# A change to a kernel

A Trainium2 kernel in raw Bass. Each change is traced through the code before it is run; then its result is given, and at the end why.

## The inputs

From the reference program:

~~~python
kernel_name = 'mk_xattn_ffn_d1_seqx_r8_f188b9'
~~~

The reference program's inputs, by name, type and shape:

~~~text
x: float32 [8, 128, 256]
ctx_2048: float32 [8, 128, 256]
L0_xattn_time_decay: float32 [256]
L0_xattn_time_first: float32 [256]
L0_ffn_norm_w: float32 [256]
L0_ffn_gate_w: float32 [32, 256]
L0_ffn_w13: float32 [32, 256, 256]
L0_ffn_w2: float32 [32, 128, 256]
L0_ffn_shared_gate_w: float32 [256, 128]
L0_ffn_shared_up_w: float32 [256, 128]
L0_ffn_shared_down_w: float32 [128, 256]
~~~

## The kernel

This version passes the check below. Parts that the changes do not touch are left out, as marked.

~~~python
import concourse.bass as bass
from concourse import mybir
from contextlib import ExitStack
F32 = mybir.dt.float32
BF16 = mybir.dt.bfloat16
I32 = mybir.dt.int32
U32 = mybir.dt.uint32
ALU = mybir.AluOpType
ACT = mybir.ActivationFunctionType
AX = mybir.AxisListType
P = 128
B, T, C = 8, 128, 256
E, K, F = 32, 4, 128
CAP = 2 * B * T * K // E
HC = C // P
ROWS_E = B * T
LN_EPS, RMS_EPS = 1e-5, 1e-6
EXP_LN = 6
PICKS = B * T * K
RW = C + 2 * K
OUTSIDE = 16384
U_MAX = 60.0
POOL_SUMS = (1, 3, 6)
FIRST = 2
W2L = 4
W13L = 8
EARLY = 8
XB = 6
AHEAD = 2
BITS = 16
SHARED_AFTER = 5
YB = 8
def xattn_moe(nc, x, ctx_in, time_decay, time_first, norm_w, gate_w, w13, w2, sh_gate, sh_up, sh_down, out):
    ctx = ExitStack()
    with ctx:
        def sb(name, shape, dt=F32):
            return ctx.enter_context(nc.sbuf_tensor(name, shape, dt))
        def sem(name):
            return ctx.enter_context(nc.semaphore(name))
        rows_in = nc.dram_tensor("rows_in", (E * ROWS_E, RW), F32, kind="Internal").ap()
        rows_out = nc.dram_tensor("rows_out", (PICKS, C), F32, kind="Internal").ap()
        last_rows = nc.dram_tensor("last_rows", (E, C), F32, kind="Internal").ap()
        x_all = sb("x_all", [P, B, C])
        v_all = sb("v_all", [P, B, C])
        base_all = sb("base_all", [P, B, C])
        gu_all = sb("gu_all", [P, 2, B, T])
        w_all = sb("w_all", [P, B, K])
        slot_all = sb("slot_all", [P, B, K], I32)
        tags = sb("tags", [P, B, 2 * K])
        beyond = sb("beyond", [P, B, K])
        fits = sb("fits", [P, B, K])
        last_all = sb("last_all", [P, B * K], I32)
        late_all = sb("late_all", [P, B * K], I32)
        halves = sb("halves", [P, E])
        bit = sb("bit", [P, E])
        big = sb("big", [P, E // BITS], I32)
        slot_max = sb("slot_max", [P, 1])
# ... lines 58 to 62 left out
        iota_e = sb("iota_e", [P, E])
# ... lines 64 to 87 left out
        S = sb("S", [P, 2, 2, HC, T])
        ND = sb("ND", [P, 2, 2, HC, T])
        ln_den = sb("ln_den", [P, 2, HC, T])
        R0 = sb("R0", [P, 2, HC, T])
        DR = sb("DR", [P, 2, HC, T])
        R = sb("R", [P, 2, HC, T])
        Y = sb("Y", [P, 2, HC, T])
# ... lines 95 to 104 left out
        n_row = sb("n_row", [P, B, RW])
        hT = sb("hT", [P, 2, HC, T])
        top8 = sb("top8", [P, 2, 8])
        idx8 = sb("idx8", [P, 2, 8], U32)
        nmax = sb("nmax", [P, 2, 1])
        ew = sb("ew", [P, B, K])
        esum = sb("esum", [P, B])
        rsum = sb("rsum", [P, B])
        onehot = sb("onehot", [P, 2, K, E])
        mask = sb("mask", [P, B, E], BF16)
        slots = sb("slots", [P, 2, E])
        picked = sb("picked", [P, 2, K, E])
        last_idx = sb("last_idx", [P, 2], I32)
        late_row = sb("late_row", [P, C])
        w13_all = sb("w13_all", [P, E, HC, 2, F])
        w2_all = sb("w2_all", [P, E, C])
        xg = [sb(f"xg{q}", [P, 2, RW]) for q in range(XB)]
        own = sb("own", [P, E, 2, K])
        owned = sb("owned", [P, E, 2])
        pick_idx = sb("pick_idx", [P, E, 2], I32)
        xT = sb("xT", [P, 2, HC, CAP])
        zeros = xT[:, :, :, :].rearrange("p j h s -> p (j h s)")[:, 0:2 * RW]
        sg = sb("sg", [P, 2, CAP])
        act_t = sb("act_t", [P, 2, CAP])
        sg_all = sb("sg_all", [P, B, T])
        yo = [w13_all[:, e].rearrange("p h a f -> p (h a f)").rearrange("p (a c) -> p a c", a=2) for e in range(E)]
        G = w2_all[:, :, :].rearrange("p (b k) c -> p b k c", b=B)
        res = v_all
        part = x_all[:, 0:2 * (K - 1), :].rearrange("p (n k) c -> p n k c", n=2)
        pool_part = n_row[:, :, :].rearrange("p b c -> p (b c)")[:, 0:(K - 1) * C].rearrange("p (k c) -> p k c", k=K - 1)
        bank = [ctx.enter_context(nc.psum_tensor(f"bank{i}", [P, 512], F32)) for i in range(8)]
        XT = [bank[j][:, :].rearrange("p (a h t) -> p a h t", a=2, h=HC) for j in range(2)]
        YT = [bank[2 + j][:, 0:C] for j in range(2)]
        NT = [bank[4 + j][:, 0:C].rearrange("p (h t) -> p h t", h=HC) for j in range(2)]
        LG = bank[6][:, 0:E]
        PO = bank[6][:, 64:64 + E]
        TOT = bank[6][:, 128:128 + E]
        SGU = bank[7][:, 0:2 * T].rearrange("p (a t) -> p a t", a=2)
        GWT = bank[7][:, 320:320 + HC * E].rearrange("p (h e) -> p h e", h=HC)
        COLT = bank[7][:, 256:256 + 3 * HC]
        FX = [bank[j][:, :].rearrange("p (h s) -> p h s", h=HC) for j in range(2)]
        FG = [bank[2 + j][:, :].rearrange("p (a s) -> p a s", a=2) for j in range(2)]
        FY = [bank[4 + j][:, :].rearrange("p (a c) -> p a c", a=2) for j in range(2)]
        names = """colT_ready cols6_done x0_in x1_in v0_in v1_in col_in gw_in sh_in sdn_in zero_set consts ident_set tri_set
            st1_done mv1_done low_done ve1_done rstd1_done nb1_done decay_e tf_clamped cols_done decay_done gwT_ready gwT_done
            ek_ready ekv_ready xt_ready col0_done scan_done nd_done ln_ready r0_ready dr_done recip_done y_ready yt_ready x1_ready st2_done
            mv2_done ve2_done rs2_done nm2_done one_rs2_done nb2_done n_ready base_ready nt_ready hT_ready lg_ready
            top_ready idx_done expert_ready nmax_done ew_ready rsum_done w_done tagged onehot_done mask_ready
            pos_ready slots_done picked_done slot_ready own_done owned_done pick_ready fits_done last_all_done last_set slot_max_done slot_top_done overflow_done fixed pickno_ready
            gu_ready gu_done sh_s sh_a tot_ready big_done bit_set halves_done beyond_done sh_y sh_b f_xt f_x f_g f_s f_a f_y f_yo tail_part res_ready weighted pool_part_done pool_res_ready""".split()
        s = {n: sem(n) for n in names}
        scattered = [sem(f"scattered{b}") for b in range(B)]
        w13_in = [sem(f"w13_in{g}") for g in range(W13L)]
        w2_in = [sem(f"w2_in{g}") for g in range(W2L)]
        xg_in = [sem(f"xg_in{q}") for q in range(XB)]
        row_out = [sem(f"row_out{q}") for q in range(YB)]
        gathered = [sem(f"gathered{b}") for b in range(B + 1)]
        last_stored = sem("last_stored")
        zeroed = [sem(f"zeroed{a}") for a in range(2)]
        last_in = sem("last_in")
        late_out = sem("late_out")
        out_done = sem("out_done")
        pool_out_done = sem("pool_out_done")
        def run(stages):
            for n in range(min(lag for lag, _ in stages), B + max(lag for lag, _ in stages)):
                for lag, stage in stages:
                    if 0 <= n - lag < B:
                        stage(n - lag, (n - lag) % 2)
        block = ctx.enter_context(nc.Block())
        @block.sync
        def _(sp):
# ... lines 176 to 186 left out
            def load_w13(g):
                sp.dma_start(w13_all[:, g * n:(g + 1) * n].rearrange("p e h a f -> p (e h) (a f)"),
                             w13[g * n:(g + 1) * n].rearrange("e (h p) f -> p (e h) f", p=P)).then_inc(w13_in[g], 16)
            def load_w2(g):
                sp.dma_start(w2_all[:, g * m:(g + 1) * m, :], w2[g * m:(g + 1) * m].rearrange("e p c -> p e c"))\
                    .then_inc(w2_in[g], 16)
# ... lines 193 to 200 left out
                load_w13(g)
                if g % 2 == 0:
                    load_w2(g // 2)
            def load_rows(e):
                sp.dma_start(xg[e % XB][:, :, :],
                             rows_in[e * ROWS_E:e * ROWS_E + CAP, :].rearrange("(a p) c -> p a c", p=P))\
                    .then_inc(xg_in[e % XB], 16)
            for b in range(B):
                sp.wait_ge(scattered[b], 16 * K)
            for e in range(XB):
                load_rows(e)
            for e in range(E):
                if e + XB < E:
                    sp.wait_ge(s["f_xt"], e + 1)
                    sp.wait_ge(s["own_done"], e + 1)
                    load_rows(e + XB)
                if e % 2 == 0 and EARLY + e // 2 < W13L:
                    load_w13(EARLY + e // 2)
                    if (EARLY + e // 2) % 2 == 0:
                        load_w2((EARLY + e // 2) // 2)
            sp.wait_ge(s["f_yo"], E)
            sp.dma_start(last_rows.rearrange("(o e) c -> o e c", o=1),
                         w13_all[P - 1:P, :, 1].rearrange("p e a f -> p e (a f)")).then_inc(last_stored, 16)
            ov = out.rearrange("b t c -> t b c")
            for q in range(YB):
                sp.wait_ge(row_out[q], 32 * E // YB)
            sp.wait_ge(s["fixed"], 1)
            picks = rows_out.rearrange("(b p k) c -> b p k c", b=B, k=K)
            for b in range(B):
                for n, ks in enumerate((slice(0, K),) if b < B - 1 else (slice(0, K // 2), slice(K // 2, K))):
                    sp.dma_start(G[:, b, ks], picks[b, :, ks, :]).then_inc(gathered[b + n], 16)
            mine = [b for b in range(B) if b not in POOL_SUMS]
            for n, b in enumerate(mine):
                sp.wait_ge(s["res_ready"], n + 1)
                sp.dma_start(ov[:, b:b + 1, :], res[:, b:b + 1, :]).then_inc(out_done, 16)
            sp.wait_ge(out_done, 16 * len(mine))
            sp.wait_ge(last_stored, 16)
        @block.gpsimd
        def _(pool):
# ... lines 240 to 249 left out
                      allow_small_or_imprecise_dtypes=True).then_inc(s["consts"], 1)
            pool.iota(slot0[:, :], [[ROWS_E, E]], base=0, channel_multiplier=0,
                      allow_small_or_imprecise_dtypes=True).then_inc(s["consts"], 1)
            pool.iota(tags[:, :, K:2 * K], [[T * K, B], [1, K]], base=-OUTSIDE, channel_multiplier=K,
                      allow_small_or_imprecise_dtypes=True).then_inc(s["pickno_ready"], 1)
            pool.wait_ge(s["ident_set"], 1)
            pool.affine_select(out=ident[:, :], in_=ident[:, :], compare_op=ALU.not_equal, fill=1.0, base=0,
# ... lines 257 to 264 left out
                pool.tensor_scalar(odd, odd, float(1 << (1 << i)), None, ALU.mult).then_inc(s["bit_set"], 1)
# ... lines 266 to 271 left out
            def norm_scales(b, j):
                pool.wait_ge(s["ve2_done"], b + 1)
                pool.tensor_tensor(rs2[:, j, :], ve2[:, j, :], neg_half[:, 0:2], ALU.pow).then_inc(s["rs2_done"], 1)
            def scatter(b, j):
                pool.wait_ge(zeroed[0], 16 * E // 2)
                if b:
                    pool.wait_ge(zeroed[1], 16 * E // 2)
                pool.wait_ge(s["n_ready"], b + 1)
                pool.wait_ge(s["tagged"], b + 1)
                pool.wait_ge(s["slot_ready"], b + 1)
                for k in range(K):
                    pool.indirect_dma_start(rows_in, bass.IndirectOffsetOnAxis(ap=slot_all[:, b, k:k + 1], axis=0),
                                            n_row[:, b, :], None)\
                        .then_inc(scattered[b], 16)
            run([(2, norm_scales), (4, scatter)])
            pool.wait_ge(s["slot_max_done"], 1)
            pool.partition_all_reduce(slot_top[:, :], slot_max[:, :], P, bass.bass_isa.ReduceOp.max).then_inc(s["slot_top_done"], 1)
            def scatter_out(e, q):
                pool.wait_ge(s["f_yo"], e + 1)
                for a in range(2):
                    pool.indirect_dma_start(rows_out, bass.IndirectOffsetOnAxis(ap=pick_idx[:, e, a:a + 1], axis=0),
                                            yo[e][:, a, :], None, bounds_check=PICKS - 1, oob_is_err=False)\
                        .then_inc(row_out[q], 16)
            pool.wait_ge(s["overflow_done"], 1)
            pool.wait_ge(s["last_all_done"], 2)
            flag = pool.value_load(overflow[0:1, 0:1], min_val=0, max_val=1)
            for e in range(E):
                scatter_out(e, e % YB)
            with pool.If(flag != 0):
                pool.wait_ge(last_stored, 16)
                for m in range(B * K):
                    pool.tensor_copy(last_idx[:, 0:1], last_all[:, m:m + 1]).then_inc(s["last_set"], 1)
                    pool.tensor_copy(last_idx[:, 1:2], late_all[:, m:m + 1]).then_inc(s["last_set"], 1)
                    pool.wait_ge(s["last_set"], 2 * m + 2)
                    pool.indirect_dma_start(late_row[:, :], None, last_rows,
                                            bass.IndirectOffsetOnAxis(ap=last_idx[:, 0:1], axis=0),
                                            bounds_check=E - 1, oob_is_err=False).then_inc(last_in, 16)
                    pool.wait_ge(last_in, 16 * (m + 1))
                    pool.indirect_dma_start(rows_out, bass.IndirectOffsetOnAxis(ap=last_idx[:, 1:2], axis=0),
                                            late_row[:, :], None, bounds_check=PICKS - 1, oob_is_err=False)\
                        .then_inc(late_out, 16)
                    pool.wait_ge(late_out, 16 * (m + 1))
            pool.sem_inc(s["fixed"], 1)
            for n, b in enumerate(POOL_SUMS):
                for k in range(K):
                    src = base_all[:, b, :] if k == 0 else pool_part[:, k - 1, :]
                    dst = res[:, b, :] if k == K - 1 else pool_part[:, k, :]
                    pool.wait_ge(s["weighted"], K * n + k + 1)
                    if k:
                        pool.wait_ge(s["pool_part_done"], (K - 1) * n + k)
                    pool.tensor_tensor(dst, G[:, b, k, :], src, ALU.add)\
                        .then_inc(s["pool_res_ready" if k == K - 1 else "pool_part_done"], 1)
        @block.scalar
        def _(act):
            for m, vec in enumerate((time_decay, time_first, norm_w)):
# ... lines 327 to 343 left out
            def exp_k(b, j):
                act.wait_ge(s["nb1_done"], 1 if b < FIRST else 2)
                if b >= 2:
                    act.wait_ge(s["xt_ready"], b - 1)
                act.activation(ek[:, j, :], x_all[:, bass.ds(b, 1), :].rearrange("p o c -> p (o c)"), ACT.Exp,
                               bias=nb1[:, bass.ds(b, 1)], scale=rstd1[:, bass.ds(b, 1)]).then_inc(s["ek_ready"], 1)
# ... lines 350 to 371 left out
            def normed(b, j):
                act.wait_ge(s["nb2_done"], b + 1)
                act.activation(n_row[:, b, 0:C], x1[:, j, :], ACT.Identity, bias=nb2[:, j, 1:2],
                               scale=rs2[:, j, 1:2]).then_inc(s["n_ready"], 1)
            def base(b, j):
                act.wait_ge(s["one_rs2_done"], b + 1)
                act.activation(base_all[:, bass.ds(b, 1), :].rearrange("p o c -> p (o c)"), x1[:, j, :], ACT.Identity,
                               bias=nb2[:, j, 0:1], scale=one_rs2[:, j, :]).then_inc(s["base_ready"], 1)
            def normed_T(b, j):
                act.wait_ge(s["nt_ready"], b + 1)
                if b >= 2:
                    act.wait_ge(s["gu_ready"], b - 1)
                for h in range(HC):
                    act.activation(hT[:, j, h, :], NT[j][:, h, :], ACT.Copy, scale=nw[:, h:h + 1]).then_inc(s["hT_ready"], 1)
            def negative_max(b, j):
                act.wait_ge(s["top_ready"], b + 1)
                if b >= 2:
                    act.wait_ge(s["ew_ready"], b - 1)
                act.activation(nmax[:, j, :], top8[:, j, 0:1], ACT.Copy, scale=-1.0).then_inc(s["nmax_done"], 1)
            def pick_weights(b, j):
                act.wait_ge(s["nmax_done"], b + 1)
                act.activation(ew[:, b, :], top8[:, j, 0:K], ACT.Exp, bias=nmax[:, j, :],
                               accum_out=esum[:, b:b + 1]).then_inc(s["ew_ready"], 1)
            def tag_rows(b, j):
                act.wait_ge(s["expert_ready"], b + 1)
                act.activation(n_row[:, b, C:RW], tags[:, b, :], ACT.Copy).then_inc(s["tagged"], 1)
            def shared_to_sbuf(b, j):
                act.wait_ge(s["gu_ready"], b + 1)
                act.activation(gu_all[:, :, b, :], SGU, ACT.Copy).then_inc(s["gu_done"], 1)
            run([(-2, exp_k), (3, negative_max), (2, shifts), (2, normed), (3, pick_weights), (0, first_reciprocal),
                 (2, normed_T), (3, shared_to_sbuf), (3, tag_rows), (2, base)])
            act.wait_ge(s["gu_done"], B)
            act.activation(sg_all[:, :, :], gu_all[:, 0], ACT.Silu).then_inc(s["sh_s"], 1)
            def rows_to_sbuf(e, j):
                act.wait_ge(s["f_xt"], e + 1)
                for h in range(HC):
                    last = act.activation(xT[:, j, h, :], FX[j][:, h, :], ACT.Copy, scale=nw[:, h:h + 1])
                last.then_inc(s["f_x"], 1)
            def silu(e, j):
                act.wait_ge(s["f_g"], e + 1)
                act.activation(sg[:, j, :], FG[j][:, 0, :], ACT.Silu).then_inc(s["f_s"], 1)
            rows_to_sbuf(0, 0)
            for e in range(E):
                if e < E - 1:
                    rows_to_sbuf(e + 1, (e + 1) % 2)
                silu(e, e % 2)
            act.wait_ge(s["sh_b"], B // 2)
            act.wait_ge(s["w_done"], 1)
            for b in POOL_SUMS:
                act.wait_ge(gathered[b], 16)
                for k in range(K):
                    act.activation(G[:, b, k, :], G[:, b, k, :], ACT.Copy, scale=w_all[:, b, k:k + 1])\
                        .then_inc(s["weighted"], 1)
            ov = out.rearrange("b t c -> t b c")
            for n, b in enumerate(POOL_SUMS):
                act.wait_ge(s["pool_res_ready"], n + 1)
                act.dma_start(ov[:, b:b + 1, :], res[:, b:b + 1, :]).then_inc(pool_out_done, 16)
            act.wait_ge(pool_out_done, 16 * len(POOL_SUMS))
        @block.vector
        def _(dve):
            def first_shift(n, lo, hi):
                dve.wait_ge(s["mv1_done"], hi)
                dve.wait_ge(s["rstd1_done"], n + 1)
                dve.scalar_tensor_tensor(out=nb1[:, lo:hi], in0=mv1[:, lo:hi, 0], scalar=-1.0, in1=rstd1[:, lo:hi],
                                         op0=ALU.mult, op1=ALU.mult).then_inc(s["nb1_done"], 1)
# ... lines 437 to 457 left out
            def others_stats(b, j):
                if b == 0:
                    dve.wait_ge(s["x1_in"], 16)
                    first_stats(FIRST, B)
            def others_shift(b, j):
                if b == 0:
                    first_shift(1, FIRST, B)
            def times_v(b, j):
                if b in (0, FIRST):
                    dve.wait_ge(s["v1_in" if b else "v0_in"], 16)
                dve.wait_ge(s["ek_ready"], b + 1)
                dve.tensor_tensor(ekv[:, j, :], ek[:, j, :], v_all[:, b, :], ALU.mult).then_inc(s["ekv_ready"], 1)
# ... lines 470 to 500 left out
            def quotient(b, j):
                dve.wait_ge(s["recip_done"], b + 1)
                if b >= 2:
                    dve.wait_ge(s["yt_ready"], b - 1)
                dve.tensor_tensor(Y[:, j], ND[:, j, 1], R[:, j], ALU.mult).then_inc(s["y_ready"], 1)
            def residual(b, j):
                dve.wait_ge(s["yt_ready"], b + 1)
                if b >= 2:
                    dve.wait_ge(s["base_ready"], b - 1)
                dve.tensor_tensor(x1[:, j, :], YT[j], x_all[:, b, :], ALU.add).then_inc(s["x1_ready"], 1)
            def stats(b, j):
                dve.wait_ge(s["x1_ready"], b + 1)
                dve.bn_stats(st2[:, j, :], x1[:, j, :]).then_inc(s["st2_done"], 1)
# ... lines 514 to 531 left out
            def top_experts(b, j):
                dve.wait_ge(s["top_ready"], b + 1)
                dve.max_index(idx8[:, j, :], top8[:, j, :], LG).then_inc(s["idx_done"], 1)
            def expert_tags(b, j):
                dve.wait_ge(s["idx_done"], b + 1)
                dve.tensor_scalar(tags[:, b, 0:K], idx8[:, j, 0:K], 1.0, None, ALU.add).then_inc(s["expert_ready"], 1)
            def one_hot(b, j):
                dve.wait_ge(s["expert_ready"], b + 1)
                dve.tensor_tensor(onehot[:, j, :, :], iota_e[:, :].unsqueeze(1).to_broadcast([P, K, E]),
                                  tags[:, b, 0:K].unsqueeze(2).to_broadcast([P, K, E]), ALU.is_equal)\
                    .then_inc(s["onehot_done"], 1)
            def picks_mask(b, j):
                dve.wait_ge(s["onehot_done"], b + 1)
                with nc.allow_low_precision("zeros and ones"):
                    dve.tensor_reduce(mask[:, b, :], onehot[:, j, :, :].rearrange("p k e -> p e k"), AX.X, ALU.add)\
                        .then_inc(s["mask_ready"], 1)
            def next_slots(b, j):
                dve.wait_ge(s["pos_ready"], b + 1)
                dve.tensor_tensor(slots[:, j, :], PO, slot0[:, :], ALU.add).then_inc(s["slots_done"], 1)
            def picked_slots(b, j):
                dve.wait_ge(s["slots_done"], b + 1)
                dve.tensor_tensor(picked[:, j], onehot[:, j, :, :], slots[:, j, :].unsqueeze(1).to_broadcast([P, K, E]),
                                  ALU.mult).then_inc(s["picked_done"], 1)
            def slot_numbers(b, j):
                dve.wait_ge(s["picked_done"], b + 1)
                with nc.allow_low_precision("row numbers are whole numbers below 2^15"):
                    dve.tensor_reduce(slot_all[:, b, :], picked[:, j], AX.X, ALU.add).then_inc(s["slot_ready"], 1)
            run([(0, scan), (3, top_logits), (0, num_den), (3, top_experts), (1, newton_product), (3, expert_tags),
                 (1, newton_step), (3, one_hot), (1, quotient), (3, picks_mask), (-1, times_v), (-1, others_stats), (0, others_shift), (1, residual),
                 (3, next_slots), (1, stats), (3, picked_slots), (1, mean_var), (3, slot_numbers), (1, variances)])
            dve.wait_ge(s["sh_s"], 1)
            dve.tensor_tensor(sg_all[:, :, :], sg_all[:, :, :], gu_all[:, 1], ALU.mult).then_inc(s["sh_a"], 1)
            dve.wait_ge(s["tot_ready"], 1)
# ... lines 565 to 573 left out
                dve.wait_ge(s["base_ready"], 2 * c + 2)
                dve.tensor_tensor(base_all[:, 2 * c:2 * c + 2, :], base_all[:, 2 * c:2 * c + 2, :], FY[c % 2],
                                  ALU.add).then_inc(s["sh_b"], 1)
            dve.wait_ge(s["ew_ready"], B)
            dve.reciprocal(rsum[:, :], esum[:, :]).then_inc(s["rsum_done"], 1)
            dve.wait_ge(s["rsum_done"], 1)
            dve.tensor_tensor(w_all[:, :, :], ew[:, :, :], rsum[:, :].unsqueeze(2).to_broadcast([P, B, K]), ALU.mult)\
                .then_inc(s["w_done"], 1)
            dve.wait_ge(s["slot_ready"], B)
            dve.wait_ge(s["expert_ready"], B)
            dve.wait_ge(s["pickno_ready"], 1)
            dve.scalar_tensor_tensor(out=beyond[:, :, :], in0=tags[:, :, 0:K], scalar=float(-ROWS_E),
                                     in1=slot_all[:, :, :], op0=ALU.mult, op1=ALU.add).then_inc(s["beyond_done"], 1)
            dve.wait_ge(s["beyond_done"], 1)
            dve.tensor_reduce(slot_max[:, :], beyond[:, :, :].rearrange("p b k -> p (b k)"), AX.X, ALU.max)\
                .then_inc(s["slot_max_done"], 1)
            dve.tensor_scalar(fits[:, :, :], beyond[:, :, :], float(CAP - ROWS_E), float(OUTSIDE), ALU.is_lt, ALU.mult)\
                .then_inc(s["fits_done"], 1)
            dve.wait_ge(s["fits_done"], 1)
            dve.scalar_tensor_tensor(out=last_all[:, :].rearrange("p (b k) -> p b k", b=B), in0=fits[:, :, :], scalar=-1.0,
                                     in1=tags[:, :, 0:K], op0=ALU.add, op1=ALU.add).then_inc(s["last_all_done"], 1)
            dve.scalar_tensor_tensor(out=late_all[:, :].rearrange("p (b k) -> p b k", b=B), in0=fits[:, :, :],
                                     scalar=float(OUTSIDE), in1=tags[:, :, K:2 * K], op0=ALU.add, op1=ALU.add)\
                .then_inc(s["last_all_done"], 1)
            dve.wait_ge(s["slot_top_done"], 1)
            dve.tensor_scalar(overflow[:, :], slot_top[:, :], float(CAP - ROWS_E), None, ALU.is_ge)\
                .then_inc(s["overflow_done"], 1)
            def picks_of_slots(e):
                rows = xg[e % XB]
                dve.wait_ge(xg_in[e % XB], 16 * (e // XB + 1))
                dve.scalar_tensor_tensor(out=own[:, e], in0=rows[:, :, C:C + K], scalar=iota_e[:, e:e + 1],
                                         in1=rows[:, :, C + K:RW], op0=ALU.is_equal, op1=ALU.mult)\
                    .then_inc(s["own_done"], 1)
                dve.wait_ge(s["own_done"], e + 1)
                dve.tensor_reduce(owned[:, e], own[:, e], AX.X, ALU.add).then_inc(s["owned_done"], 1)
                dve.wait_ge(s["owned_done"], e + 1)
                dve.tensor_scalar(pick_idx[:, e, :], owned[:, e], float(OUTSIDE), None, ALU.add)\
                    .then_inc(s["pick_ready"], 1)
            def gated(e, j):
                dve.wait_ge(s["f_s"], e + 1)
                dve.tensor_tensor(act_t[:, j, :], sg[:, j, :], FG[j][:, 1, :], ALU.mult).then_inc(s["f_a"], 1)
            def rows_out_to_sbuf(e):
                dve.wait_ge(s["f_y"], e + 1)
                dve.tensor_copy(yo[e], FY[e % 2]).then_inc(s["f_yo"], 1)
            for e in range(AHEAD):
                picks_of_slots(e)
            for e in range(E):
# ... lines 621 to 623 left out
                if e + AHEAD < E:
                    picks_of_slots(e + AHEAD)
            rows_out_to_sbuf(E - 1)
            dve.wait_ge(s["sh_b"], B // 2)
            dve.wait_ge(s["w_done"], 1)
            mine = [b for b in range(B) if b not in POOL_SUMS]
            for n, b in enumerate(mine):
                dve.wait_ge(gathered[b], 16)
                for k in range(K):
                    src = base_all[:, b, :] if k == 0 else part[:, n % 2, k - 1, :]
                    dst = res[:, b, :] if k == K - 1 else part[:, n % 2, k, :]
                    if k:
                        dve.wait_ge(s["tail_part"], (K - 1) * n + k)
                    if b == B - 1 and k == K // 2:
                        dve.wait_ge(gathered[B], 16)
                    dve.scalar_tensor_tensor(out=dst, in0=G[:, b, k, :], scalar=w_all[:, b, k:k + 1], in1=src,
                                             op0=ALU.mult, op1=ALU.add)\
                        .then_inc(s["res_ready" if k == K - 1 else "tail_part"], 1)
        @block.tensor
        def _(pe):
            pe.wait_ge(s["ident_set"], 2)
# ... lines 645 to 743 left out
            def down_half(e, j, a):
                return nc.tensor.matmul(FY[j][:, a, :], act_t[:, j, a * P:(a + 1) * P], w2_all[:, e, :],
                                        start=True, stop=True)
# ... lines 747 to 754 left out
            def second(e):
                return flags[e // BITS] & (1 << e % BITS)
# ... lines 757 to 764 left out
_INS = ['x', 'ctx_2048', 'L0_xattn_time_decay', 'L0_xattn_time_first', 'L0_ffn_norm_w', 'L0_ffn_gate_w',
        'L0_ffn_w13', 'L0_ffn_w2', 'L0_ffn_shared_gate_w', 'L0_ffn_shared_up_w', 'L0_ffn_shared_down_w']
def kernel(**inputs):
# ... lines 768 to 773 left out
    for name in _INS:
        a = _np.ascontiguousarray(inputs[name])
        arrays[f"in_{name}_dram"] = a
        args.append(nc.dram_tensor(f"in_{name}_dram", a.shape, _mybir.dt.from_np(a.dtype), kind="ExternalInput").ap())
    args.append(nc.dram_tensor("out_dram", (B, T, C), _mybir.dt.float32, kind="ExternalOutput").ap())
# ... lines 779 to 782 left out
~~~

## The check

Each version is built for the chip and then run in the instruction-level simulator with its race detector on. The run must end, and the outputs must be finite and agree with the reference within bounds. A version can fail by a data race, a semaphore race, a deadlock, NaN or inf, wrong values, a read of memory that it has not written, or a refusal by the build. The simulator fills memory that was never written with NaN and refuses most reads of bytes that still belong to an earlier tile.

## Change 1, to the kernel above

~~~diff
--- before.py
+++ after.py
@@ -16,11 +16,13 @@
 ROWS_E = B * T
 LN_EPS, RMS_EPS = 1e-5, 1e-6
 EXP_LN = 6
-PICKS = B * T * K
-RW = C + 2 * K
+RW = C + 2 * K + 2
+TAG, EXPW, NORM, ROW = C, C + K, C + 2 * K, C + 2 * K + 1
+ACCS = 2
+SPARE = 2 * P
+ACC = SPARE + B * T
 OUTSIDE = 16384
 U_MAX = 60.0
-POOL_SUMS = (1, 3, 6)
 FIRST = 2
 W2L = 4
 W13L = 8
@@ -38,19 +40,19 @@
         def sem(name):
             return ctx.enter_context(nc.semaphore(name))
         rows_in = nc.dram_tensor("rows_in", (E * ROWS_E, RW), F32, kind="Internal").ap()
-        rows_out = nc.dram_tensor("rows_out", (PICKS, C), F32, kind="Internal").ap()
+        sums = nc.dram_tensor("sums", (ACCS * ACC, C), F32, kind="Internal").ap()
         last_rows = nc.dram_tensor("last_rows", (E, C), F32, kind="Internal").ap()
         x_all = sb("x_all", [P, B, C])
         v_all = sb("v_all", [P, B, C])
         base_all = sb("base_all", [P, B, C])
         gu_all = sb("gu_all", [P, 2, B, T])
-        w_all = sb("w_all", [P, B, K])
         slot_all = sb("slot_all", [P, B, K], I32)
-        tags = sb("tags", [P, B, 2 * K])
         beyond = sb("beyond", [P, B, K])
         fits = sb("fits", [P, B, K])
         last_all = sb("last_all", [P, B * K], I32)
         late_all = sb("late_all", [P, B * K], I32)
+        late_rows = sb("late_rows", [P, B, K])
+        spare = sb("spare", [P, ACCS, 2])
         halves = sb("halves", [P, E])
         bit = sb("bit", [P, E])
         big = sb("big", [P, E // BITS], I32)
@@ -107,15 +109,14 @@
         top8 = sb("top8", [P, 2, 8])
         idx8 = sb("idx8", [P, 2, 8], U32)
         nmax = sb("nmax", [P, 2, 1])
-        ew = sb("ew", [P, B, K])
         esum = sb("esum", [P, B])
-        rsum = sb("rsum", [P, B])
         onehot = sb("onehot", [P, 2, K, E])
         mask = sb("mask", [P, B, E], BF16)
         slots = sb("slots", [P, 2, E])
         picked = sb("picked", [P, 2, K, E])
         last_idx = sb("last_idx", [P, 2], I32)
         late_row = sb("late_row", [P, C])
+        late_sum = sb("late_sum", [P, C])
         w13_all = sb("w13_all", [P, E, HC, 2, F])
         w2_all = sb("w2_all", [P, E, C])
         xg = [sb(f"xg{q}", [P, 2, RW]) for q in range(XB)]
@@ -124,14 +125,13 @@
         pick_idx = sb("pick_idx", [P, E, 2], I32)
         xT = sb("xT", [P, 2, HC, CAP])
         zeros = xT[:, :, :, :].rearrange("p j h s -> p (j h s)")[:, 0:2 * RW]
+        zero_rows = zeros[:, 0:2 * C]
         sg = sb("sg", [P, 2, CAP])
         act_t = sb("act_t", [P, 2, CAP])
         sg_all = sb("sg_all", [P, B, T])
         yo = [w13_all[:, e].rearrange("p h a f -> p (h a f)").rearrange("p (a c) -> p a c", a=2) for e in range(E)]
-        G = w2_all[:, :, :].rearrange("p (b k) c -> p b k c", b=B)
-        res = v_all
-        part = x_all[:, 0:2 * (K - 1), :].rearrange("p (n k) c -> p n k c", n=2)
-        pool_part = n_row[:, :, :].rearrange("p b c -> p (b c)")[:, 0:(K - 1) * C].rearrange("p (k c) -> p k c", k=K - 1)
+        raw = [w2_all[:, e, :] for e in range(E)]
+        G = (x_all, v_all)
         bank = [ctx.enter_context(nc.psum_tensor(f"bank{i}", [P, 512], F32)) for i in range(8)]
         XT = [bank[j][:, :].rearrange("p (a h t) -> p a h t", a=2, h=HC) for j in range(2)]
         YT = [bank[2 + j][:, 0:C] for j in range(2)]
@@ -149,22 +149,23 @@
             st1_done mv1_done low_done ve1_done rstd1_done nb1_done decay_e tf_clamped cols_done decay_done gwT_ready gwT_done
             ek_ready ekv_ready xt_ready col0_done scan_done nd_done ln_ready r0_ready dr_done recip_done y_ready yt_ready x1_ready st2_done
             mv2_done ve2_done rs2_done nm2_done one_rs2_done nb2_done n_ready base_ready nt_ready hT_ready lg_ready
-            top_ready idx_done expert_ready nmax_done ew_ready rsum_done w_done tagged onehot_done mask_ready
+            top_ready idx_done expert_ready nmax_done ew_ready norm_done onehot_done mask_ready
             pos_ready slots_done picked_done slot_ready own_done owned_done pick_ready fits_done last_all_done last_set slot_max_done slot_top_done overflow_done fixed pickno_ready
-            gu_ready gu_done sh_s sh_a tot_ready big_done bit_set halves_done beyond_done sh_y sh_b f_xt f_x f_g f_s f_a f_y f_yo tail_part res_ready weighted pool_part_done pool_res_ready""".split()
+            gu_ready gu_done sh_s sh_a tot_ready big_done bit_set halves_done beyond_done sh_y sh_b f_xt f_x f_g f_s f_a f_y f_yo f_raw res_ready late_weighted""".split()
         s = {n: sem(n) for n in names}
         scattered = [sem(f"scattered{b}") for b in range(B)]
         w13_in = [sem(f"w13_in{g}") for g in range(W13L)]
         w2_in = [sem(f"w2_in{g}") for g in range(W2L)]
         xg_in = [sem(f"xg_in{q}") for q in range(XB)]
         row_out = [sem(f"row_out{q}") for q in range(YB)]
-        gathered = [sem(f"gathered{b}") for b in range(B + 1)]
+        sum_in = [sem(f"sum_in{c}") for c in range(B // 2)]
+        sums_zeroed = sem("sums_zeroed")
+        base_stored = sem("base_stored")
         last_stored = sem("last_stored")
         zeroed = [sem(f"zeroed{a}") for a in range(2)]
         last_in = sem("last_in")
         late_out = sem("late_out")
         out_done = sem("out_done")
-        pool_out_done = sem("pool_out_done")
         def run(stages):
             for n in range(min(lag for lag, _ in stages), B + max(lag for lag, _ in stages)):
                 for lag, stage in stages:
@@ -201,6 +202,9 @@
                 load_w13(g)
                 if g % 2 == 0:
                     load_w2(g // 2)
+            sp.dma_start(sums[0:SPARE].rearrange("(p a) c -> p (a c)", a=2), zero_rows).then_inc(sums_zeroed, 16)
+            sp.dma_start(sums[ACC:2 * ACC].rearrange("(p n a) c -> p n (a c)", p=P, a=2),
+                         zero_rows.unsqueeze(1).to_broadcast([P, ACC // (2 * P), 2 * C])).then_inc(sums_zeroed, 16)
             def load_rows(e):
                 sp.dma_start(xg[e % XB][:, :, :],
                              rows_in[e * ROWS_E:e * ROWS_E + CAP, :].rearrange("(a p) c -> p a c", p=P))\
@@ -209,31 +213,32 @@
                 sp.wait_ge(scattered[b], 16 * K)
             for e in range(XB):
                 load_rows(e)
+            sp.wait_ge(s["sh_b"], B // 2)
+            sp.dma_start(sums[SPARE:ACC].rearrange("(b p) c -> p b c", p=P), base_all[:, :, :]).then_inc(base_stored, 16)
             for e in range(E):
                 if e + XB < E:
                     sp.wait_ge(s["f_xt"], e + 1)
-                    sp.wait_ge(s["own_done"], e + 1)
+                    sp.wait_ge(s["f_yo"], e + 1)
                     load_rows(e + XB)
                 if e % 2 == 0 and EARLY + e // 2 < W13L:
                     load_w13(EARLY + e // 2)
                     if (EARLY + e // 2) % 2 == 0:
                         load_w2((EARLY + e // 2) // 2)
-            sp.wait_ge(s["f_yo"], E)
-            sp.dma_start(last_rows.rearrange("(o e) c -> o e c", o=1),
-                         w13_all[P - 1:P, :, 1].rearrange("p e a f -> p e (a f)")).then_inc(last_stored, 16)
+            sp.wait_ge(s["f_raw"], E)
+            sp.dma_start(last_rows.rearrange("(o e) c -> o e c", o=1), w2_all[P - 1:P, :, :]).then_inc(last_stored, 16)
             ov = out.rearrange("b t c -> t b c")
             for q in range(YB):
                 sp.wait_ge(row_out[q], 32 * E // YB)
             sp.wait_ge(s["fixed"], 1)
-            picks = rows_out.rearrange("(b p k) c -> b p k c", b=B, k=K)
-            for b in range(B):
-                for n, ks in enumerate((slice(0, K),) if b < B - 1 else (slice(0, K // 2), slice(K // 2, K))):
-                    sp.dma_start(G[:, b, ks], picks[b, :, ks, :]).then_inc(gathered[b + n], 16)
-            mine = [b for b in range(B) if b not in POOL_SUMS]
-            for n, b in enumerate(mine):
-                sp.wait_ge(s["res_ready"], n + 1)
-                sp.dma_start(ov[:, b:b + 1, :], res[:, b:b + 1, :]).then_inc(out_done, 16)
-            sp.wait_ge(out_done, 16 * len(mine))
+            for c in range(B // 2):
+                for a in range(ACCS):
+                    lo = a * ACC + SPARE + 2 * c * T
+                    sp.dma_start(G[a][:, 2 * c:2 * c + 2, :], sums[lo:lo + 2 * T].rearrange("(b p) c -> p b c", p=P))\
+                        .then_inc(sum_in[c], 16)
+            for c in range(B // 2):
+                sp.wait_ge(s["res_ready"], c + 1)
+                sp.dma_start(ov[:, 2 * c:2 * c + 2, :], G[0][:, 2 * c:2 * c + 2, :]).then_inc(out_done, 16)
+            sp.wait_ge(out_done, 16 * B // 2)
             sp.wait_ge(last_stored, 16)
         @block.gpsimd
         def _(pool):
@@ -250,7 +255,9 @@
                       allow_small_or_imprecise_dtypes=True).then_inc(s["consts"], 1)
             pool.iota(slot0[:, :], [[ROWS_E, E]], base=0, channel_multiplier=0,
                       allow_small_or_imprecise_dtypes=True).then_inc(s["consts"], 1)
-            pool.iota(tags[:, :, K:2 * K], [[T * K, B], [1, K]], base=-OUTSIDE, channel_multiplier=K,
+            pool.iota(n_row[:, :, ROW:RW], [[T, B], [1, 1]], base=SPARE, channel_multiplier=1,
+                      allow_small_or_imprecise_dtypes=True).then_inc(s["pickno_ready"], 1)
+            pool.iota(spare[:, :, :], [[ACC, ACCS], [P, 2]], base=0, channel_multiplier=1,
                       allow_small_or_imprecise_dtypes=True).then_inc(s["pickno_ready"], 1)
             pool.wait_ge(s["ident_set"], 1)
             pool.affine_select(out=ident[:, :], in_=ident[:, :], compare_op=ALU.not_equal, fill=1.0, base=0,
@@ -277,7 +284,8 @@
                 if b:
                     pool.wait_ge(zeroed[1], 16 * E // 2)
                 pool.wait_ge(s["n_ready"], b + 1)
-                pool.wait_ge(s["tagged"], b + 1)
+                pool.wait_ge(s["ew_ready"], b + 1)
+                pool.wait_ge(s["norm_done"], b + 1)
                 pool.wait_ge(s["slot_ready"], b + 1)
                 for k in range(K):
                     pool.indirect_dma_start(rows_in, bass.IndirectOffsetOnAxis(ap=slot_all[:, b, k:k + 1], axis=0),
@@ -288,17 +296,22 @@
             pool.partition_all_reduce(slot_top[:, :], slot_max[:, :], P, bass.bass_isa.ReduceOp.max).then_inc(s["slot_top_done"], 1)
             def scatter_out(e, q):
                 pool.wait_ge(s["f_yo"], e + 1)
+                if e >= ACCS:
+                    pool.wait_ge(row_out[(e - ACCS) % YB], 32 * ((e - ACCS) // YB + 1))
                 for a in range(2):
-                    pool.indirect_dma_start(rows_out, bass.IndirectOffsetOnAxis(ap=pick_idx[:, e, a:a + 1], axis=0),
-                                            yo[e][:, a, :], None, bounds_check=PICKS - 1, oob_is_err=False)\
-                        .then_inc(row_out[q], 16)
+                    pool.indirect_dma_start(sums, bass.IndirectOffsetOnAxis(ap=pick_idx[:, e, a:a + 1], axis=0),
+                                            yo[e][:, a, :], None, compute_op=ALU.add).then_inc(row_out[q], 16)
             pool.wait_ge(s["overflow_done"], 1)
             pool.wait_ge(s["last_all_done"], 2)
             flag = pool.value_load(overflow[0:1, 0:1], min_val=0, max_val=1)
+            pool.wait_ge(sums_zeroed, 32)
+            pool.wait_ge(base_stored, 16)
             for e in range(E):
                 scatter_out(e, e % YB)
             with pool.If(flag != 0):
                 pool.wait_ge(last_stored, 16)
+                for q in range(YB):
+                    pool.wait_ge(row_out[q], 32 * E // YB)
                 for m in range(B * K):
                     pool.tensor_copy(last_idx[:, 0:1], last_all[:, m:m + 1]).then_inc(s["last_set"], 1)
                     pool.tensor_copy(last_idx[:, 1:2], late_all[:, m:m + 1]).then_inc(s["last_set"], 1)
@@ -307,20 +320,13 @@
                                             bass.IndirectOffsetOnAxis(ap=last_idx[:, 0:1], axis=0),
                                             bounds_check=E - 1, oob_is_err=False).then_inc(last_in, 16)
                     pool.wait_ge(last_in, 16 * (m + 1))
-                    pool.indirect_dma_start(rows_out, bass.IndirectOffsetOnAxis(ap=last_idx[:, 1:2], axis=0),
-                                            late_row[:, :], None, bounds_check=PICKS - 1, oob_is_err=False)\
-                        .then_inc(late_out, 16)
+                    pool.tensor_scalar(late_sum[:, :], late_row[:, :], n_row[:, m // K, EXPW + m % K:EXPW + m % K + 1],
+                                       n_row[:, m // K, NORM:NORM + 1], ALU.mult, ALU.mult).then_inc(s["late_weighted"], 1)
+                    pool.wait_ge(s["late_weighted"], m + 1)
+                    pool.indirect_dma_start(sums, bass.IndirectOffsetOnAxis(ap=last_idx[:, 1:2], axis=0),
+                                            late_sum[:, :], None, compute_op=ALU.add).then_inc(late_out, 16)
                     pool.wait_ge(late_out, 16 * (m + 1))
             pool.sem_inc(s["fixed"], 1)
-            for n, b in enumerate(POOL_SUMS):
-                for k in range(K):
-                    src = base_all[:, b, :] if k == 0 else pool_part[:, k - 1, :]
-                    dst = res[:, b, :] if k == K - 1 else pool_part[:, k, :]
-                    pool.wait_ge(s["weighted"], K * n + k + 1)
-                    if k:
-                        pool.wait_ge(s["pool_part_done"], (K - 1) * n + k)
-                    pool.tensor_tensor(dst, G[:, b, k, :], src, ALU.add)\
-                        .then_inc(s["pool_res_ready" if k == K - 1 else "pool_part_done"], 1)
         @block.scalar
         def _(act):
             for m, vec in enumerate((time_decay, time_first, norm_w)):
@@ -390,16 +396,13 @@
                 act.activation(nmax[:, j, :], top8[:, j, 0:1], ACT.Copy, scale=-1.0).then_inc(s["nmax_done"], 1)
             def pick_weights(b, j):
                 act.wait_ge(s["nmax_done"], b + 1)
-                act.activation(ew[:, b, :], top8[:, j, 0:K], ACT.Exp, bias=nmax[:, j, :],
+                act.activation(n_row[:, b, EXPW:EXPW + K], top8[:, j, 0:K], ACT.Exp, bias=nmax[:, j, :],
                                accum_out=esum[:, b:b + 1]).then_inc(s["ew_ready"], 1)
-            def tag_rows(b, j):
-                act.wait_ge(s["expert_ready"], b + 1)
-                act.activation(n_row[:, b, C:RW], tags[:, b, :], ACT.Copy).then_inc(s["tagged"], 1)
             def shared_to_sbuf(b, j):
                 act.wait_ge(s["gu_ready"], b + 1)
                 act.activation(gu_all[:, :, b, :], SGU, ACT.Copy).then_inc(s["gu_done"], 1)
             run([(-2, exp_k), (3, negative_max), (2, shifts), (2, normed), (3, pick_weights), (0, first_reciprocal),
-                 (2, normed_T), (3, shared_to_sbuf), (3, tag_rows), (2, base)])
+                 (2, normed_T), (3, shared_to_sbuf), (2, base)])
             act.wait_ge(s["gu_done"], B)
             act.activation(sg_all[:, :, :], gu_all[:, 0], ACT.Silu).then_inc(s["sh_s"], 1)
             def rows_to_sbuf(e, j):
@@ -410,23 +413,19 @@
             def silu(e, j):
                 act.wait_ge(s["f_g"], e + 1)
                 act.activation(sg[:, j, :], FG[j][:, 0, :], ACT.Silu).then_inc(s["f_s"], 1)
+            def last_to_sbuf(e):
+                act.wait_ge(s["f_yo"], e + 1)
+                act.activation(raw[e][P - 32:P, :], FY[e % 2][P - 32:P, 1, :], ACT.Copy).then_inc(s["f_raw"], 1)
+            act.wait_ge(sums_zeroed, 32)
             rows_to_sbuf(0, 0)
             for e in range(E):
                 if e < E - 1:
                     rows_to_sbuf(e + 1, (e + 1) % 2)
+                if e >= 2:
+                    last_to_sbuf(e - 2)
                 silu(e, e % 2)
-            act.wait_ge(s["sh_b"], B // 2)
-            act.wait_ge(s["w_done"], 1)
-            for b in POOL_SUMS:
-                act.wait_ge(gathered[b], 16)
-                for k in range(K):
-                    act.activation(G[:, b, k, :], G[:, b, k, :], ACT.Copy, scale=w_all[:, b, k:k + 1])\
-                        .then_inc(s["weighted"], 1)
-            ov = out.rearrange("b t c -> t b c")
-            for n, b in enumerate(POOL_SUMS):
-                act.wait_ge(s["pool_res_ready"], n + 1)
-                act.dma_start(ov[:, b:b + 1, :], res[:, b:b + 1, :]).then_inc(pool_out_done, 16)
-            act.wait_ge(pool_out_done, 16 * len(POOL_SUMS))
+            last_to_sbuf(E - 2)
+            last_to_sbuf(E - 1)
         @block.vector
         def _(dve):
             def first_shift(n, lo, hi):
@@ -534,11 +533,12 @@
                 dve.max_index(idx8[:, j, :], top8[:, j, :], LG).then_inc(s["idx_done"], 1)
             def expert_tags(b, j):
                 dve.wait_ge(s["idx_done"], b + 1)
-                dve.tensor_scalar(tags[:, b, 0:K], idx8[:, j, 0:K], 1.0, None, ALU.add).then_inc(s["expert_ready"], 1)
+                dve.tensor_scalar(n_row[:, b, TAG:TAG + K], idx8[:, j, 0:K], 1.0, None, ALU.add)\
+                    .then_inc(s["expert_ready"], 1)
             def one_hot(b, j):
                 dve.wait_ge(s["expert_ready"], b + 1)
                 dve.tensor_tensor(onehot[:, j, :, :], iota_e[:, :].unsqueeze(1).to_broadcast([P, K, E]),
-                                  tags[:, b, 0:K].unsqueeze(2).to_broadcast([P, K, E]), ALU.is_equal)\
+                                  n_row[:, b, TAG:TAG + K].unsqueeze(2).to_broadcast([P, K, E]), ALU.is_equal)\
                     .then_inc(s["onehot_done"], 1)
             def picks_mask(b, j):
                 dve.wait_ge(s["onehot_done"], b + 1)
@@ -556,9 +556,12 @@
                 dve.wait_ge(s["picked_done"], b + 1)
                 with nc.allow_low_precision("row numbers are whole numbers below 2^15"):
                     dve.tensor_reduce(slot_all[:, b, :], picked[:, j], AX.X, ALU.add).then_inc(s["slot_ready"], 1)
+            def pick_norm(b, j):
+                dve.wait_ge(s["ew_ready"], b + 1)
+                dve.reciprocal(n_row[:, b, NORM:NORM + 1], esum[:, b:b + 1]).then_inc(s["norm_done"], 1)
             run([(0, scan), (3, top_logits), (0, num_den), (3, top_experts), (1, newton_product), (3, expert_tags),
                  (1, newton_step), (3, one_hot), (1, quotient), (3, picks_mask), (-1, times_v), (-1, others_stats), (0, others_shift), (1, residual),
-                 (3, next_slots), (1, stats), (3, picked_slots), (1, mean_var), (3, slot_numbers), (1, variances)])
+                 (3, next_slots), (1, stats), (3, picked_slots), (1, mean_var), (3, slot_numbers), (3, pick_norm), (1, variances)])
             dve.wait_ge(s["sh_s"], 1)
             dve.tensor_tensor(sg_all[:, :, :], sg_all[:, :, :], gu_all[:, 1], ALU.mult).then_inc(s["sh_a"], 1)
             dve.wait_ge(s["tot_ready"], 1)
@@ -574,15 +577,10 @@
                 dve.wait_ge(s["base_ready"], 2 * c + 2)
                 dve.tensor_tensor(base_all[:, 2 * c:2 * c + 2, :], base_all[:, 2 * c:2 * c + 2, :], FY[c % 2],
                                   ALU.add).then_inc(s["sh_b"], 1)
-            dve.wait_ge(s["ew_ready"], B)
-            dve.reciprocal(rsum[:, :], esum[:, :]).then_inc(s["rsum_done"], 1)
-            dve.wait_ge(s["rsum_done"], 1)
-            dve.tensor_tensor(w_all[:, :, :], ew[:, :, :], rsum[:, :].unsqueeze(2).to_broadcast([P, B, K]), ALU.mult)\
-                .then_inc(s["w_done"], 1)
             dve.wait_ge(s["slot_ready"], B)
             dve.wait_ge(s["expert_ready"], B)
-            dve.wait_ge(s["pickno_ready"], 1)
-            dve.scalar_tensor_tensor(out=beyond[:, :, :], in0=tags[:, :, 0:K], scalar=float(-ROWS_E),
+            dve.wait_ge(s["pickno_ready"], 2)
+            dve.scalar_tensor_tensor(out=beyond[:, :, :], in0=n_row[:, :, TAG:TAG + K], scalar=float(-ROWS_E),
                                      in1=slot_all[:, :, :], op0=ALU.mult, op1=ALU.add).then_inc(s["beyond_done"], 1)
             dve.wait_ge(s["beyond_done"], 1)
             dve.tensor_reduce(slot_max[:, :], beyond[:, :, :].rearrange("p b k -> p (b k)"), AX.X, ALU.max)\
@@ -591,30 +589,36 @@
                 .then_inc(s["fits_done"], 1)
             dve.wait_ge(s["fits_done"], 1)
             dve.scalar_tensor_tensor(out=last_all[:, :].rearrange("p (b k) -> p b k", b=B), in0=fits[:, :, :], scalar=-1.0,
-                                     in1=tags[:, :, 0:K], op0=ALU.add, op1=ALU.add).then_inc(s["last_all_done"], 1)
-            dve.scalar_tensor_tensor(out=late_all[:, :].rearrange("p (b k) -> p b k", b=B), in0=fits[:, :, :],
-                                     scalar=float(OUTSIDE), in1=tags[:, :, K:2 * K], op0=ALU.add, op1=ALU.add)\
-                .then_inc(s["last_all_done"], 1)
+                                     in1=n_row[:, :, TAG:TAG + K], op0=ALU.add, op1=ALU.add).then_inc(s["last_all_done"], 1)
+            dve.scalar_tensor_tensor(out=late_rows[:, :, :], in0=beyond[:, :, :], scalar=float(CAP - ROWS_E),
+                                     in1=n_row[:, :, ROW:RW].to_broadcast([P, B, K]), op0=ALU.is_ge, op1=ALU.mult)\
+                .then_inc(s["fits_done"], 1)
+            dve.wait_ge(s["fits_done"], 2)
+            dve.tensor_scalar(late_all[:, :], late_rows[:, :, :].rearrange("p b k -> p (b k)"), spare[:, 0, 0:1], None,
+                              ALU.max).then_inc(s["last_all_done"], 1)
             dve.wait_ge(s["slot_top_done"], 1)
             dve.tensor_scalar(overflow[:, :], slot_top[:, :], float(CAP - ROWS_E), None, ALU.is_ge)\
                 .then_inc(s["overflow_done"], 1)
             def picks_of_slots(e):
                 rows = xg[e % XB]
                 dve.wait_ge(xg_in[e % XB], 16 * (e // XB + 1))
-                dve.scalar_tensor_tensor(out=own[:, e], in0=rows[:, :, C:C + K], scalar=iota_e[:, e:e + 1],
-                                         in1=rows[:, :, C + K:RW], op0=ALU.is_equal, op1=ALU.mult)\
+                dve.scalar_tensor_tensor(out=own[:, e], in0=rows[:, :, TAG:TAG + K], scalar=iota_e[:, e:e + 1],
+                                         in1=rows[:, :, EXPW:EXPW + K], op0=ALU.is_equal, op1=ALU.mult)\
                     .then_inc(s["own_done"], 1)
+                dve.scalar_tensor_tensor(out=pick_idx[:, e, :], in0=rows[:, :, ROW], scalar=float(e % ACCS * ACC),
+                                         in1=spare[:, e % ACCS, :], op0=ALU.add, op1=ALU.max).then_inc(s["pick_ready"], 1)
                 dve.wait_ge(s["own_done"], e + 1)
                 dve.tensor_reduce(owned[:, e], own[:, e], AX.X, ALU.add).then_inc(s["owned_done"], 1)
-                dve.wait_ge(s["owned_done"], e + 1)
-                dve.tensor_scalar(pick_idx[:, e, :], owned[:, e], float(OUTSIDE), None, ALU.add)\
-                    .then_inc(s["pick_ready"], 1)
             def gated(e, j):
                 dve.wait_ge(s["f_s"], e + 1)
                 dve.tensor_tensor(act_t[:, j, :], sg[:, j, :], FG[j][:, 1, :], ALU.mult).then_inc(s["f_a"], 1)
             def rows_out_to_sbuf(e):
                 dve.wait_ge(s["f_y"], e + 1)
-                dve.tensor_copy(yo[e], FY[e % 2]).then_inc(s["f_yo"], 1)
+                dve.wait_ge(s["owned_done"], e + 1)
+                for a in range(2):
+                    last = dve.tensor_scalar(yo[e][:, a, :], FY[e % 2][:, a, :], owned[:, e, a:a + 1],
+                                             xg[e % XB][:, a, NORM:NORM + 1], ALU.mult, ALU.mult)
+                last.then_inc(s["f_yo"], 1)
             for e in range(AHEAD):
                 picks_of_slots(e)
             for e in range(E):
@@ -624,21 +628,10 @@
                 if e + AHEAD < E:
                     picks_of_slots(e + AHEAD)
             rows_out_to_sbuf(E - 1)
-            dve.wait_ge(s["sh_b"], B // 2)
-            dve.wait_ge(s["w_done"], 1)
-            mine = [b for b in range(B) if b not in POOL_SUMS]
-            for n, b in enumerate(mine):
-                dve.wait_ge(gathered[b], 16)
-                for k in range(K):
-                    src = base_all[:, b, :] if k == 0 else part[:, n % 2, k - 1, :]
-                    dst = res[:, b, :] if k == K - 1 else part[:, n % 2, k, :]
-                    if k:
-                        dve.wait_ge(s["tail_part"], (K - 1) * n + k)
-                    if b == B - 1 and k == K // 2:
-                        dve.wait_ge(gathered[B], 16)
-                    dve.scalar_tensor_tensor(out=dst, in0=G[:, b, k, :], scalar=w_all[:, b, k:k + 1], in1=src,
-                                             op0=ALU.mult, op1=ALU.add)\
-                        .then_inc(s["res_ready" if k == K - 1 else "tail_part"], 1)
+            for c in range(B // 2):
+                dve.wait_ge(sum_in[c], 16 * ACCS)
+                dve.tensor_tensor(G[0][:, 2 * c:2 * c + 2, :], G[0][:, 2 * c:2 * c + 2, :], G[1][:, 2 * c:2 * c + 2, :],
+                                  ALU.add).then_inc(s["res_ready"], 1)
         @block.tensor
         def _(pe):
             pe.wait_ge(s["ident_set"], 2)
~~~

### Trace

1. The hunks in order.
   - Constants: RW 264→266; TAG=256, EXPW=260, NORM=264, ROW=265; ACC=256+1024=1280.
   - DRAM `sums` (2560 rows) replaces `rows_out`. Tiles `late_rows`, `spare`, `late_sum` come; `w_all`, `tags`, `ew`, `rsum` go. `raw` aliases `w2_all`; `G=(x_all, v_all)`.
   - Semaphores: `norm_done`, `f_raw`, `late_weighted`, `sum_in`, `sums_zeroed`, `base_stored` come; `tagged`, `rsum_done`, `w_done`, `gathered` and the tail ones go.
   - SP: zeroes `sums`, stores `base_all`, gates row loads on `f_yo`, reads two accumulators back.
   - Pool: two iotas, new scatter waits, accumulating `scatter_out`, weighted late path; Pool tail sum removed.
   - ACT: weights go to `n_row`, `tag_rows` removed, `last_to_sbuf` added, tail removed.
   - DVE: tags and norms go into `n_row`, new `late_all`, new `pick_idx`, weighted `yo`, final two-way add.

2. Layout of `n_row`. Columns 0:256 come from `normed`, 256:260 from `expert_tags`, 260:264 from `pick_weights`, 264 from `pick_norm`, and 265 from the Pool iota. All 266 have a writer. Scatter waits `n_ready`, `ew_ready`, `norm_done` and `slot_ready`. The tag write precedes `slot_ready` through `onehot_done`, `mask_ready`, `pos_ready`, `slots_done` and `picked_done`. Is the iota column ordered before the DMA? Scatter has no `pickno_ready` wait. The iotas precede the `affine_select` on Pool, PE begins with `pe.wait_ge(s["ident_set"], 2)`, and `n_ready` depends on PE products. The Trainium skill warns that consecutive Pool instructions are no barrier between cores, but completion of an instruction needs all eight cores, and each serves its instructions in order. So the completed `affine_select` implies the completed iotas.

3. Does `pick_norm` close a cycle? At DVE step n it waits `ew_ready` for batch n-3. ACT reaches `pick_weights(n-3)` after `exp_k(n+2)`, `negative_max(n-3)`, `shifts(n-2)` and `normed(n-2)`.
   - `exp_k` needs `xt_ready` for batch n, whose `times_v` ran at DVE step n-1.
   - `negative_max` needs `top_ready`, earlier in DVE step n.
   - The norm chain needs Pool `norm_scales(n-2)`, which needs `ve2_done` from DVE step n-1 and sits behind `scatter(n-5)`. That scatter needs `norm_done` from DVE step n-2.
   
   Every dependency points backwards. At the last trip n=10, batch 7 follows the same order. The bodies of `shifts` and `variances` are partly left out; the visible counts give no cycle.

4. Zeroing `sums`. `sums[0:256]` as "(p a) c" is [128,512], matching `zero_rows`. `sums[1280:2560]` has n=5, and `ACC // (2 * P)` = 5. The base store covers rows 256:1280 as b*128+p, exactly the iota value 256+128b+p. The three regions tile all 2560 rows. The source aliases `xT`; ACT waits `sums_zeroed` 32 before `rows_to_sbuf(0, 0)`, so no overwrite occurs under the reads. SP's wait for the zero fill is in a left-out stretch, ahead of the existing zeroing transfers. `sp.wait_ge(s["sh_b"], B // 2)` wants 4; the DVE loop over c gives 4 without needing later SP loads.

5. Indices of the accumulating scatter. A real row for odd e has ROW+1280, between 1536 and 2559; `spare[:,1,:]` is at most 1280+255, so max keeps the real row. An empty zeroed row has ROW 0 and takes 1280+p or 1280+128+p. Even e gives 256..1279 or 0..255. All are in bounds without a bounds check. Can a destination repeat within expert e? A token picks an expert once, and spare rows differ by partition and half, so the two halves also touch disjoint rows.

6. Ordering of read-modify-writes. Page "DMA: Bandwidth & Descriptors" of the Trainium skill says an accumulate beside another access of the same bytes can lose a write. Experts 0 and 1 use different accumulators. e=2 waits `row_out[0]`≥32, both DMAs of e=0. e=10 waits `row_out[0]`≥64 (e=0 and 8). e=31 waits `row_out[5]`≥128 (e=5,13,21,29). The next increment on that semaphore is issued only later, so no foreign increment meets the wait. Accumulator 0 is seeded by base before `pool.wait_ge(base_stored, 16)` passes. Ordered.

7. Weighted output. `owned[:, e]` is the matching exponential and column NORM is the reciprocal of the sum; their product is the old `w_all`. Empty rows give 0·0 times a finite FY. One PSUM tensor input and two fp32 [P,1] scalars are legal. `dve.wait_ge(s["owned_done"], e + 1)` covers the first scalar; `xg_in` was waited in `picks_of_slots(e)`. Can xg be overwritten before the late NORM read? `load_rows(e+6)` waits `f_yo`≥e+1: xg0 is refilled only after expert 0's output. `f_yo` is on the second DVE instruction; DVE is FIFO, so both halves and the earlier `pick_idx` write are complete.

8. `last_to_sbuf(e)` reads bank 4+e%2, partitions 96:128. It waits `f_yo`≥e+1, so DVE's read of that bank is over. Does PE overwrite it at e+2? `down_half(e+2)` consumes `act_t`, made by `gated(e+2)` after `f_s`, from `silu(e+2)`, which ACT issues after `last_to_sbuf(e)`. ACT is strict FIFO, so the read is done first. Writing `raw[e]` into `w2_all` follows the down product of e, since `f_y` precedes `f_yo`. `f_raw` reaches 30 in the loop plus 2 = 32 = E.

9. New wait inside the expert loop: ACT at e waits `f_yo`≥e-1 before `silu(e)`. At e=2 that is expert 0's output, needing nothing past `silu(1)`. At e=31 it is expert 29's. The DVE lines 621 to 623 and PE's loop are left out; `rows_out_to_sbuf(E - 1)` after the loop shows a lag of one, so expert e-2's copy belongs to DVE iteration e-1, needing nothing past `silu(e-1)`. `picks_of_slots(e+1)` there needs the load gated on `f_yo`≥e-4. No cycle shows.

10. Late path, entered only if `flag != 0`. `late_all` is ROW when the position is ≥256, else p from `spare[:, 0, 0:1]`: always in bounds. But non-late partitions gather nothing (`last_idx` ≥16384), while `tensor_scalar` reads all 128 partitions of `late_row`. Are those bytes written? No printed line fills `late_row`; a fill could lie in left-out set-up lines. If absent and an expert has more than 256 of its mean 128 picks, NaN is read. Overflow is twice the mean, so entry depends on the inputs, which are not printed in detail. The rest is ordered: `row_out` all at 128, then `late_weighted`, then `late_out` per m.

11. `late_all` on DVE: `fits_done` goes 1 then 2, each waited; `pickno_ready` 2 covers ROW and `spare`. `beyond` still gives pos-1024, so overflow keeps its meaning. `last_rows` now holds unweighted rows, weighted by the late pick's own factors.

12. The tail. `sum_in[c]` gets 2·16=32 and DVE waits 16·2=32. `x_all` and `v_all` are overwritten after all `row_out`, hence after every DVE use of them, and ACT's `exp_k` reads are behind `ek_ready`. `out_done` gets 4·16=64, equal to `16 * B // 2`. Every removed semaphore's printed waits are gone too. SBUF growth is below 1 KiB per partition; the total cannot be formed.

13. Weighing. The riskiest new access on the normal path is the unreturned accumulate into `sums`, closed by `pool.wait_ge(row_out[(e - ACCS) % YB], 32 * ((e - ACCS) // YB + 1))` with disjoint rows. The one open fault is the read of `late_row` under overflow, conditional on data and on unseen set-up lines. The forecast is a pass.

Verdict before the run: it passes the check (chance of passing: 82 in 100).

### Result

The version passed the check. It also gave the right result on a Trainium2 chip.

## Why change 1 passed

A near version failed with a data race:

~~~text
PsumBankConflict: PSUM bank conflict (core 0): DVE READ(bank4) and the earlier Activation READ(bank4) both use PSUM bank 4, partitions 96-127, and nothing orders them: the earlier instruction is Activation instruction #140 and engine DVE is only synchronized with Activation instructions through #139.
Prior Instruction I-1434 : ACT Activation wait:S[f_y]>=1 out=[dt.float32@w2_all_set+786432:[[8192, 32], [1, 256]]] in=[dt.float32@bank4_set+49408:[[512, 32], [1, 256]], 0, 1, 0] func=ActivationFunctionType.Copy  update:S[f_raw]++1
[cut]
~~~

From that version to this one:

~~~diff
--- before.py
+++ after.py
@@ -415,5 +415,5 @@
                 act.activation(sg[:, j, :], FG[j][:, 0, :], ACT.Silu).then_inc(s["f_s"], 1)
             def last_to_sbuf(e):
-                act.wait_ge(s["f_y"], e + 1)
+                act.wait_ge(s["f_yo"], e + 1)
                 act.activation(raw[e][P - 32:P, :], FY[e % 2][P - 32:P, 1, :], ACT.Copy).then_inc(s["f_raw"], 1)
             act.wait_ge(sums_zeroed, 32)
@@ -422,7 +422,8 @@
                 if e < E - 1:
                     rows_to_sbuf(e + 1, (e + 1) % 2)
+                if e >= 2:
+                    last_to_sbuf(e - 2)
                 silu(e, e % 2)
-                if e:
-                    last_to_sbuf(e - 1)
+            last_to_sbuf(E - 2)
             last_to_sbuf(E - 1)
         @block.vector
~~~

The easiest place to break is PSUM bank `4 + e % 2`, which two engines now read. `rows_out_to_sbuf(e)` reads `FY[e % 2]` on DVE over all partitions, and `last_to_sbuf(e)` reads `FY[e % 2][P - 32:P, 1, :]` on ACT. The Trainium skill's PSUM page gives the rule: two engines on one bank and 32-partition quadrant at once collide, reads against reads included.

The near version had ACT wait for `f_y`, the semaphore DVE also waits for, so one PE result released both readers. Its message shows this: ACT I-1434, `wait:S[f_y]>=1`, reads bank4, partitions 96-127, and a DVE read is synchronized only through Activation #139, not #140. The DVE instruction is not named; it is likely the read in `rows_out_to_sbuf(0)`.

Here `act.wait_ge(s["f_yo"], e + 1)` starts ACT's read only after DVE's second `tensor_scalar` for expert e completes. The next users of that bank follow through `silu(e + 2)`: ACT issues it after `last_to_sbuf(e)`, then come `f_s`, `gated(e + 2)`, `f_a`, and the down product that reads `act_t`. The second hunk moves the copy to `e - 2`, before `silu(e, e % 2)`, and adds `last_to_sbuf(E - 2)`. The `f_yo` wait with the old placement was not run.

The trace in hindsight. The forecast was right. Step 8 decided it: the `f_yo` wait puts ACT's read after DVE's, and `silu(e+2)` keeps PE's next write behind it. Step 13 ranked the accumulate into `sums` as the riskiest access, while the near version broke on the bank read closed in step 8. Steps 3, 4, 9 and 10 rested partly on left-out lines (`shifts`, `variances`, the zero fill, the expert loops, a possible fill of `late_row`); the pass settles the doubts of cycles and of the zero fill in the simulator. The doubt about `late_row` in step 10 stays open unless the check's inputs overflow an expert, which nothing printed shows.

To carry over. When a change gives a second engine a read of a PSUM bank and quadrant, check that it waits for the first reader's completion, not just for the producer's semaphore that both readers share, and that the bank's next users wait for the new reader.
